# A change to a kernel

A Trainium2 kernel in raw Bass. Each change is traced through the code before it is run; then its result is given, and at the end why.

## The inputs

From the reference program:

~~~python
kernel_name = 'mk_lm_tower_d1_tok_ids1024_r4_d7b0c0'
~~~

The reference program's inputs, by name, type and shape:

~~~text
x: int32 [16, 128]
L0_tok_head_emb: float32 [2500, 256]
L0_tok_head_w: float32 [256, 256]
L0_tok_tail_emb0: float32 [12500, 64]
L0_tok_tail_lin0: float32 [64, 256]
L0_tok_tail_emb1: float32 [32500, 64]
L0_tok_tail_lin1: float32 [64, 256]
L0_tok_tail_emb2: float32 [15000, 16]
L0_tok_tail_lin2: float32 [16, 256]
L0_attn_Wq: float32 [256, 256]
L0_attn_bq: float32 [256]
L0_attn_Wk: float32 [256, 256]
L0_attn_bk: float32 [256]
L0_attn_Wv: float32 [256, 256]
L0_attn_bv: float32 [256]
L0_ffn_w1: float32 [1024, 256]
L0_ffn_conv_w: float32 [1024, 1, 3]
L0_ffn_conv_b: float32 [1024]
L0_ffn_w2: float32 [256, 1024]
~~~

## The kernel

This version passes the check below. Parts that the changes do not touch are left out, as marked.

~~~python
from contextlib import ExitStack
import concourse.bass as bass
from concourse import mybir
ALU = mybir.AluOpType
ACT = mybir.ActivationFunctionType
AX = mybir.AxisListType
F32 = mybir.dt.float32
BF16 = mybir.dt.bfloat16
I32 = mybir.dt.int32
NB = 16
L = 128
D = 256
KC = D // 128
NH = 16
HD = D // NH
NG = 4
GH = NH // NG
GW = GH * L
SV = L + HD
SW = L + 2 * HD
HID = 1024
HC = HID // 128
CUTS = [0, 2500, 15000, 47500, 62500]
WIDTHS = [256, 64, 64, 16]
COLS = [0, 256, 320, 384, 400]
EC = [128, 128, 128, 16]
NITER = 6
LN_EPS = 1e-5
RSQRT_BITS = float(0x5F3759DF - 0x80000000)
FAR = float(1 << 24)
MAGIC = 1.5 * 2.0 ** 23
def lm_tower(nc, tok, head_emb, tail_emb0, tail_emb1, tail_emb2, wcat, wq, wk, wv, bq, bk, bv,
             w1, w2, conv_w, conv_b, out):
    tables = [head_emb, tail_emb0, tail_emb1, tail_emb2]
    with ExitStack() as ctx:
        def sb(name, shape, dt=F32):
            return ctx.enter_context(nc.sbuf_tensor(name, shape, dt))
        def sem(name):
            return ctx.enter_context(nc.semaphore(name))
# ... lines 40 to 58 left out
        ones = sb("ones", [128, 128])
# ... lines 60 to 75 left out
        idx_all = sb("idx_all", [128, NB + 1, 4], I32)
        idx_now = sb("idx_now", [128, 4], I32)
        emb = carve("A", [128, COLS[-1]])
# ... lines 79 to 82 left out
        qT = carve("A", [128, KC, L])
        kT = carve("A", [128, KC, 2, L])
# ... lines 85 to 91 left out
        buf2 = sb("buf2", [128, NG * GH * SW])
        S = buf1[:, :].rearrange("p (j i l) -> p j i l", j=NG, i=GH)
        E = S
# ... lines 95 to 97 left out
        Q = buf2[:, 0:NG * GW].rearrange("p (j i l) -> p j i l", j=NG, i=GH)
# ... lines 99 to 108 left out
        W = carve("B", [128, NG, GH, L])
# ... lines 110 to 128 left out
        pmax = carve("B", [128, L])
        act_q = carve("B", [128, HC, L], BF16)
        bank = [ctx.enter_context(nc.psum_tensor(f"bank{k}", [128, 512], F32)) for k in range(4)]
        pair1 = ctx.enter_context(nc.psum_tensor("pair1", [128, 2, 512], F32))
        one1 = ctx.enter_context(nc.psum_tensor("one1", [128, 512], F32))
        one2 = ctx.enter_context(nc.psum_tensor("one2", [128, 512], F32))
        def front_of(n):
            return pair1[:, 0, :] if isinstance(n, int) and n == 1 else one2
        tok_loaded = sem("tok_loaded")
        wa_loaded = sem("wa_loaded")
        wb_loaded = sem("wb_loaded")
        w1_loaded = sem("w1_loaded")
        w2_loaded = sem("w2_loaded")
        cw_loaded = sem("cw_loaded")
        emb_loaded = sem("emb_loaded")
        ident_ready = sem("ident_ready")
        ones_ready = sem("ones_ready")
        const_steps = sem("const_steps")
        parity_ready = sem("parity_ready")
        idx_steps = sem("idx_steps")
        idx_ready = sem("idx_ready")
        pool_steps = sem("pool_steps")
        embT_ready = sem("embT_ready")
        embT_copied = sem("embT_copied")
# ... lines 153 to 158 left out
        xT_ready = sem("xT_ready")
# ... lines 160 to 164 left out
        scores_ready = sem("scores_ready")
# ... lines 166 to 211 left out
        h_dram = nc.dram_tensor("h_dram", (NB, L, D), F32, kind="Internal").ap()
        def gy_views(b, par, j):
            gy = pair1[:, :, 0:2 * SV].rearrange("p t (a l) -> p t a l", a=2)
            og, oy = (0, L) if par else (HD, 0)
            g = (G_all[:, bass.ds(b * NG + j, 1), :].rearrange("p o (t a l) -> p (o t) a l", t=2, a=2), gy[:, :, :, og:og + L])
            ys = [(Y_all[:, bass.ds(b * D + t * 128 + j * 32, 32)].rearrange("p (a d) -> p a d", a=2), gy[:, t, :, oy:oy + HD])
                  for t in range(2)]
            return g, ys
        block = ctx.enter_context(nc.Block())
        N_WA, N_WB = 2, 6
        IT = NITER - 1
        @block.sync
        def _(sp):
            sp.dma_start(tok_i[:, :], tok).then_inc(tok_loaded, 16)
            sp.dma_start(wcat_sb[:, 0:3, :], wcat[0:384, :].rearrange("(c p) n -> p c n", p=128)).then_inc(wa_loaded, 16)
            sp.dma_start(wcat_sb[0:16, 3, :], wcat[384:400, :]).then_inc(wa_loaded, 16)
            for dst, src in ((wq_sb, wq), (wk_sb, wk), (wv_sb, wv)):
                sp.dma_start(dst[:, :, :], src.rearrange("(c p) n -> p c n", p=128)).then_inc(wb_loaded, 16)
            sp.dma_start(bq_sb[:, :], bq).then_inc(wb_loaded, 16)
            sp.dma_start(bk_sb[:, :], bk).then_inc(wb_loaded, 16)
            sp.dma_start(bv_sb[:, :], bv.partition_broadcast(128)).then_inc(wb_loaded, 16)
            sp.dma_start(cw_sb[:, :, :], conv_w).then_inc(cw_loaded, 16)
            sp.dma_start(cb_sb[:, :], conv_b).then_inc(cw_loaded, 16)
            with sp.Fori(0, NB) as b:
                sp.wait_ge(h_copied, b + 1)
                sp.dma_start(h_dram[bass.ds(b, 1)].rearrange("a l d -> (a l) d"), h_row[:, :]).then_inc(h_stored, 16)
            sp.wait_ge(h_stored, 16 * NB)
            sp.wait_ge(v_copied, NB)
            sp.wait_ge(emb_loaded, 64 * (NB + 1))
            sp.dma_start(w_f.rearrange("p (c n) -> p c n", c=KC), w1.rearrange("(c p) n -> p c n", p=128)).then_inc(w1_loaded, 16)
            sp.wait_ge(w_quantized, 1)
            sp.dma_start(w_f.rearrange("p (c n) -> p c n", c=HC), w2.rearrange("(c p) n -> p c n", p=128)).then_inc(w2_loaded, 16)
            def store(b):
                sp.wait_ge(y_copied, b + 1)
                sp.dma_start(out[bass.ds(b, 1)].rearrange("a l d -> (a l) d"), y_out[:, :]).then_inc(y_stored, 16)
            def load_h(b):
                sp.dma_start(h_in[:, :], h_dram[bass.ds(b, 1)].rearrange("a l d -> (a l) d")).then_inc(h_loaded, 16)
            load_h(0)
            sp.wait_ge(h2_ready, 1)
            load_h(1)
            with sp.Fori(2, NB) as b:
                store(b - 2)
                sp.wait_ge(y_stored, 16 * (b - 1))
                sp.wait_ge(h2_ready, b)
                load_h(b)
            store(NB - 2)
            store(NB - 1)
            sp.wait_ge(y_stored, 16 * NB)
        @block.gpsimd
        def _(pool):
            def prepare(b):
                if not (isinstance(b, int) and b == 0):
                    pool.wait_ge(embT_ready, b)
                nc.gpsimd.tensor_copy(idx_now[:, :], idx_all[:, bass.ds(b, 1), :].rearrange("p a t -> p (a t)")).then_inc(pool_steps, 1)
                nc.gpsimd.memset(emb[:, :], 0.0).then_inc(pool_steps, 1)
                pool.wait_ge(pool_steps, 2 * b + 2)
            def gather(b):
                for t in range(4):
                    nc.gpsimd.indirect_dma_start(
                        out=emb[:, COLS[t]:COLS[t + 1]], out_offset=None, in_=tables[t],
                        in_offset=bass.IndirectOffsetOnAxis(ap=idx_now[:, t:t + 1], axis=0),
                        bounds_check=CUTS[t + 1] - CUTS[t] - 1, oob_is_err=False).then_inc(emb_loaded, 16)
            def divide(b, j):
                pool.wait_ge(rinv_ready, NG * b + j + 1)
                s = S[:, j, :, :]
                nc.gpsimd.tensor_tensor(s, s, rinv[:, j, :].unsqueeze(2).to_broadcast([128, GH, L]), ALU.mult).then_inc(s_ready, 1)
            nc.gpsimd.memset(ones[:, :], 1.0).then_inc(ones_ready, 1)
            nc.gpsimd.memset(ident[:, :], 0.0).then_inc(const_steps, 1)
            pool.wait_ge(const_steps, 1)
            nc.gpsimd.affine_select(out=ident[:, :], in_=ident[:, :], compare_op=ALU.not_equal, fill=1.0, base=0,
                                    pattern=[[-1, 128]], channel_multiplier=1).then_inc(ident_ready, 1)
            pool.wait_ge(idx_ready, 1)
            prepare(0)
            gather(0)
            prepare(1)
            gather(1)
            divide(0, 0)
            prepare(2)
            gather(2)
            def body(b, more=True):
                divide(b, 1)
                divide(b, 2)
                if more:
                    prepare(b + 3)
                divide(b, 3)
                if more:
                    gather(b + 3)
                if not (isinstance(b, int) and b == NB - 1):
                    divide(b + 1, 0)
            with pool.Fori(0, NB - 2) as b:
                body(b)
            body(NB - 2, more=False)
            body(NB - 1, more=False)
            pool.wait_ge(emb_loaded, 64 * (NB + 1))
        @block.tensor
        def _(pe):
            def front_embT(n):
                front = front_of(n)
                pe.wait_ge(emb_loaded, 64 * (n + 1))
                if not (isinstance(n, int) and n < 2):
                    pe.wait_ge(v_copied, n)
                for c in range(4):
                    mm = pe.transpose(front[0:EC[c], c * L:(c + 1) * L], emb[:, c * 128:c * 128 + EC[c]], ident[:, :])
                mm.then_inc(embT_ready, 1)
            def front_h(n):
                front = front_of(n)
                pe.wait_ge(embT_copied, n + 1)
                for c in range(4):
                    mm = pe.matmul(front[:, 0:D], embT[0:EC[c], c, :], wcat_sb[0:EC[c], c, :], start=(c == 0), stop=(c == 3))
                mm.then_inc(h_ready, 1)
            def front_xT(n):
                front = front_of(n)
                pe.wait_ge(xhat_ready, n + 1)
                for c in range(KC):
                    mm = pe.transpose(front[:, c * L:(c + 1) * L], xhat[:, c * 128:(c + 1) * 128], ident[:, :])
                mm.then_inc(xT_ready, 1)
            def front_qk(n):
                front = front_of(n)
                pe.wait_ge(xT_copied, n + 1)
                for m, w in enumerate((wq_sb, wk_sb)):
                    for t in range(KC):
                        o = (m * KC + t) * L
                        for c in range(KC):
                            mm = pe.matmul(front[:, o:o + L], w[:, c, t * 128:(t + 1) * 128], xT[:, c, :],
                                           start=(c == 0), stop=(c == KC - 1))
                mm.then_inc(qk_ready, 1)
            def front_v(n):
                pe.wait_ge(qk_copied, n + 1)
                for c in range(KC):
                    mm = pe.matmul(one2[:, 0:D], xT[:, c, :], wv_sb[:, c, :], start=(c == 0), stop=(c == KC - 1))
                mm.then_inc(v_ready, 1)
            def scores(n, t=None):
                if t in (None, 0):
                    pe.wait_ge(qk_copied, n + 1)
                    if not (isinstance(n, int) and n == 0):
                        pe.wait_ge(exp_ready, NG * n)
                for t in range(KC) if t is None else (t,):
                    for j in range(NG):
                        r = slice(32 * j, 32 * j + 32)
                        mm = pe.matmul(bank[j][:, t * 2 * L:(t + 1) * 2 * L], qT[r, t, :],
                                       kT[r, t, :, :].rearrange("p a l -> p (a l)"), start=True, stop=True)
                        if t == KC - 1:
                            mm.then_inc(scores_ready, 1)
            def transpose_s(b, j):
                pe.wait_ge(s_ready, NG * b + j + 1)
                if j > 0:
                    pe.wait_ge(st_copied, NG * b + j)
                for i in range(GH):
                    mm = pe.transpose(one1[:, i * L:(i + 1) * L], S[:, j, i, :], ident[:, :])
                mm.then_inc(st_ready, 1)
            def gram(b, par, j):
                pe.wait_ge(st_copied, NG * b + j + 1)
                if j in (1, 2):
                    pe.wait_ge(gy_copied_a, 2 * b + j)
                elif j == 3:
                    pe.wait_ge(gy_copied_v, 2 * b + 1)
                elif not (isinstance(b, int) and b == 0):
                    pe.wait_ge(gy_copied_v, 2 * b)
                for i in range(GH):
                    t, a = i // 2, i % 2
                    mm = pe.matmul(pair1[:, t, a * SV:(a + 1) * SV], stv[:, j, i, HD:HD + L],
                                   stv[:, j, i, par * HD:par * HD + SV], start=True, stop=True)
                mm.then_inc(gy_ready, 1)
            pe.wait_ge(ident_ready, 1)
            front_embT(0)
            pe.wait_ge(wa_loaded, 16 * N_WA)
            front_h(0)
            front_embT(1)
            front_xT(0)
            front_h(1)
            pe.wait_ge(wb_loaded, 16 * N_WB)
            front_qk(0)
            scores(0)
            front_v(0)
            front_xT(1)
            front_qk(1)
            def body(b, par, ahead=True):
                n = b + 2
                last = isinstance(b, int) and b == NB - 1
                transpose_s(b, 0)
                if not last:
                    front_v(b + 1)
                transpose_s(b, 1)
                gram(b, par, 0)
                if ahead:
                    front_embT(n)
                transpose_s(b, 2)
                if ahead:
                    front_h(n)
                gram(b, par, 1)
                if not last:
                    scores(b + 1, 0)
                transpose_s(b, 3)
                gram(b, par, 2)
                if ahead:
                    front_xT(n)
                if not last:
                    scores(b + 1, 1)
                if ahead:
                    front_qk(n)
                gram(b, par, 3)
            with pe.Fori(0, NB - 2, 2) as b:
                body(b, 0)
                body(b + 1, 1)
            body(NB - 2, 0, ahead=False)
            body(NB - 1, 1, ahead=False)
            pe.wait_ge(c_steps, 2)
            pe.transpose(one2[0:1, 0:128], cmax[:, 1:2], ident[:, :]).then_inc(ct_ready, 1)
            pe.wait_ge(ones_ready, 1)
            pe.wait_ge(c_steps, 5)
            pe.matmul(one2[:, 128:129], ones[0:1, :], cone[0:1, 2:3], start=True, stop=True).then_inc(cb_ready, 1)
            def q_step(b, it, g):
                if it == 0:
                    pe.wait_ge(e0_ready, NG * b + g + 1)
                    if not (isinstance(b, int) and b == 0):
                        pe.wait_ge(e6_copied, NG * (b - 1) + g + 1)
                else:
                    pe.wait_ge(e_copied, NG * (IT * b + it - 1) + g + 1)
                for i in range(GH):
                    mm = pe.matmul(bank[g][:, i * L:(i + 1) * L], E[:, g, i, :], E[:, g, i, :], start=True, stop=True)
                mm.then_inc(q_ready, 1)
            def p_step(b, it, g):
                pe.wait_ge(w_ready, NG * (NITER * b + it) + g + 1)
                for i in range(GH):
                    mm = pe.matmul(bank[g][:, i * L:(i + 1) * L], Q[:, g, i, :], W[:, g, i, :], start=True, stop=True)
                mm.then_inc(e_ready if it < IT else e6_ready, 1)
            def head_cols(g, i):
                o = (i // 2) * 128 + g * 32 + (i % 2) * HD
                return o
            def ey_step(b, k):
                g = k // 2
                if k % 2 == 0:
                    pe.wait_ge(e6_copied, NG * b + g + 1)
                for i in (2 * (k % 2), 2 * (k % 2) + 1):
                    o = head_cols(g, i)
                    mm = pe.matmul(one1[:, o:o + HD], E6[:, g, i, :], Y_all[:, bass.ds(b * D + o, HD)], start=True, stop=True)
                if k == 7:
                    mm.then_inc(ey_ready, 1)
            def ff_inputs(f):
                pe.wait_ge(a_ready, f + 1)
                aT_ps = one2[:, 0:KC * L // 2].bitcast(BF16)
                for c in range(KC):
                    mm = pe.transpose(aT_ps[:, c * L:(c + 1) * L], a_q[:, c * 128:(c + 1) * 128], ident_b[:, :])
                mm.then_inc(aT_ready, 1)
                pe.matmul(one1[:, 256:256 + L], ones[:, :], diag[:, 0, :], start=True, stop=True).then_inc(g1_ready, 1)
            def ff_hidden(f):
                pe.wait_ge(aT_copied, f + 1)
                for c in range(HC):
                    for k in range(KC):
                        mm = pe.matmul(pair1[:, c // 4, (c % 4) * L:(c % 4 + 1) * L], w1_q[:, k, c * 128:(c + 1) * 128],
                                       aT[:, k, :], start=(k == 0), stop=(k == KC - 1))
                mm.then_inc(hid_ready, 1)
            def ff_max(f):
                pe.wait_ge(pmax_ready, f + 1)
                pe.transpose(one2[:, 0:128], pmax[:, :], ident[:, :]).then_inc(pmaxT_ready, 1)
            def ff_rows(f):
                pe.wait_ge(s2_ready, f + 1)
                pe.matmul(one2[:, 128:128 + L], ones[:, :], diag[:, 1, :], start=True, stop=True).then_inc(s2row_ready, 1)
            def ff_out(f):
                pe.wait_ge(act_q_ready, f + 1)
                for c in range(HC):
                    mm = pe.matmul(one2[:, 256:512], act_q[:, c, :], w2_q[:, c, :], start=(c == 0), stop=(c == HC - 1))
                mm.then_inc(y_ready, 1)
            def weight_sum(k):
                pe.wait_ge(wq_steps, 5 * k + 1)
                pe.matmul(one2[:, k:k + 1], ones[:, :], wsum[:, k:k + 1], start=True, stop=True).then_inc(wsum_ready, 1)
            def batch(b, ff=True):
                f = b - 1
                for it in range(NITER):
                    for g in range(NG):
                        q_step(b, it, g)
                        if ff and it == 0:
                            ey_step(f, g)
                        if ff and (it, g) == (2, 3):
                            ff_inputs(f)
                        if not ff and it in (2, 4) and g == 0:
                            weight_sum(it // 2 - 1)
                    for g in range(NG):
                        p_step(b, it, g)
                        if ff and it == 0:
                            ey_step(f, NG + g)
                        if ff and (it, g) == (2, 0):
                            ff_hidden(f)
                        if ff and (it, g) == (4, 1):
                            ff_max(f)
                        if ff and (it, g) == (4, 3):
                            ff_rows(f)
                        if ff and (it, g) == (5, 3):
                            ff_out(f)
# ... lines 501 to 511 left out
        def _(sc):
            def embT_copy(n):
                front = front_of(n)
                sc.wait_ge(embT_ready, n + 1)
                sc.activation(embT[:, 0:3, :], front[:, 0:3 * L].rearrange("p (c l) -> p c l", c=3), ACT.Copy)
                sc.activation(embT[0:16, 3, :], front[0:16, 3 * L:4 * L], ACT.Copy).then_inc(embT_copied, 1)
            def xT_copy(n):
                front = front_of(n)
                sc.wait_ge(xT_ready, n + 1)
                sc.activation(xT[:, :, :], front[:, 0:KC * L].rearrange("p (c l) -> p c l", c=KC), ACT.Copy).then_inc(xT_copied, 1)
            def exps(b, j):
                sc.wait_ge(max_ready, NG * b + j + 1)
                for i in range(GH):
                    ins = sc.activation(S[:, j, i, :], bank[j][:, i * L:(i + 1) * L], ACT.Exp, bias=nmax[:, j, i:i + 1],
                                        accum_out=rsum[:, j, i:i + 1])
                ins.then_inc(exp_ready, 1)
            def st_copy(b, j):
                sc.wait_ge(st_ready, NG * b + j + 1)
                sc.activation(stv[:, j, :, HD:HD + L], one1[:, :].rearrange("p (i l) -> p i l", i=GH), ACT.Copy).then_inc(st_copied, 1)
            def gy_copy_a(b, par, j):
                sc.wait_ge(gy_ready, NG * b + j + 1)
                g, ys = gy_views(b, par, j)
                sc.activation(g[0], g[1], ACT.Copy)
                for y in ys:
                    ins = sc.activation(y[0], y[1], ACT.Copy)
                ins.then_inc(gy_copied_a, 1)
            embT_copy(0)
            embT_copy(1)
            xT_copy(0)
            exps(0, 0)
            exps(0, 1)
            xT_copy(1)
            exps(0, 2)
            def body(b, par, ahead=True):
                n = b + 2
                last = isinstance(b, int) and b == NB - 1
                st_copy(b, 0)
                exps(b, 3)
                st_copy(b, 1)
                if ahead:
                    embT_copy(n)
                st_copy(b, 2)
                gy_copy_a(b, par, 0)
                gy_copy_a(b, par, 1)
                st_copy(b, 3)
                if ahead:
                    xT_copy(n)
                if not last:
                    exps(b + 1, 0)
                    exps(b + 1, 1)
                if not last:
                    exps(b + 1, 2)
            with sc.Fori(0, NB - 2, 2) as b:
                body(b, 0)
                body(b + 1, 1)
            body(NB - 2, 0, ahead=False)
            body(NB - 1, 1, ahead=False)
            sc.wait_ge(e0_ready, 1)
            sc.activation(warm[:, :], ninvc[:, :], ACT.Silu)
            def q_copy(b, it, g):
                sc.wait_ge(q_ready, NG * (NITER * b + it) + g + 1)
                sc.activation(Q[:, g, :, :], bank[g][:, :].rearrange("p (i l) -> p i l", i=GH), ACT.Copy).then_inc(q_copied, 1)
            def e_copy(b, it, g):
                sc.wait_ge(e_ready, NG * (IT * b + it) + g + 1)
                sc.activation(E[:, g, :, :], bank[g][:, :].rearrange("p (i l) -> p i l", i=GH), ACT.Copy, scale=0.25).then_inc(e_copied, 1)
            def e6_copy(b, g):
                sc.wait_ge(e6_ready, NG * b + g + 1)
                sc.activation(E6[:, g, :, :], bank[g][:, :].rearrange("p (i l) -> p i l", i=GH), ACT.Copy, scale=0.25).then_inc(e6_copied, 1)
            def ff_inputs(f):
                sc.wait_ge(aT_ready, f + 1)
                sc.activation(aT[:, :, :], one2[:, 0:KC * L // 2].bitcast(BF16).rearrange("p (c l) -> p c l", c=KC), ACT.Copy).then_inc(aT_copied, 1)
                sc.wait_ge(g1_ready, f + 1)
                sc.activation(rowsc[:, 0, :], one1[:, 256:256 + L], ACT.Copy).then_inc(g1_copied, 1)
            def ff_silu(f, half):
                sc.wait_ge(conv_ready, 2 * f + half + 1)
                a = act[:, 4 * half:4 * half + 4, :]
                ins = sc.activation(a, a, ACT.Silu)
                if half == 1:
                    ins.then_inc(silu_ready, 1)
            def ff_rows(f):
                sc.wait_ge(s2row_ready, f + 1)
                sc.activation(rowsc[:, 1, :], one2[:, 128:128 + L], ACT.Copy).then_inc(s2row_copied, 1)
            def batch(b, ff=True):
                f = b - 1
                for it in range(NITER):
                    for g in range(NG):
                        q_copy(b, it, g)
                        if ff and it == 4 and g < 2:
                            ff_silu(f, g)
                    if ff and it == 2:
                        ff_inputs(f)
                    for g in range(NG):
                        if it < IT:
                            e_copy(b, it, g)
                        else:
                            e6_copy(b, g)
                    if ff and it == 4:
                        ff_rows(f)
# ... lines 610 to 617 left out
        def _(dve):
# ... lines 619 to 629 left out
            dve.memset(idx_all[:, NB, :], int(FAR))
            dve.tensor_tensor(idx_all[:, 0:NB, :].rearrange("p b t -> p t b"), rel_f[:, :, :], neg_f[:, :, :], ALU.max).then_inc(idx_ready, 1)
            dve.wait_ge(ident_ready, 1)
            dve.tensor_reduce(parity[:, 0:1], ident[:, :].rearrange("p (g a d) -> p a g d", a=2, d=HD)[:, 0], AX.XY, ALU.add)
            dve.tensor_reduce(parity[:, 1:2], ident[:, :].rearrange("p (g a d) -> p a g d", a=2, d=HD)[:, 1], AX.XY, ALU.add).then_inc(const_steps, 1)
            dve.tensor_copy(ident_b[:, :], ident[:, :]).then_inc(const_steps, 1)
            dve.wait_ge(const_steps, 3)
            dve.tensor_scalar(parity[:, :], parity[:, :], 0.25, None, ALU.mult).then_inc(parity_ready, 1)
            dve.wait_ge(parity_ready, 1)
            LS = 11
            def rsqrt(var, r, steps, base):
                def then(ins, k):
                    ins.then_inc(steps, 1)
                    dve.wait_ge(steps, base + k)
                v, half, t, y = (r[:, k:k + 1] for k in range(4))
                then(dve.tensor_scalar(v, var, LN_EPS, None, ALU.add), 1)
                dve.tensor_scalar(half, v, 0.5, None, ALU.mult).then_inc(steps, 1)
                then(dve.tensor_scalar(y.bitcast(I32), v.bitcast(I32), -0.5, RSQRT_BITS, ALU.mult, ALU.add), 3)
                for k in range(3):
                    then(dve.tensor_scalar(t, y, y, half, ALU.mult, ALU.mult), 4 + 2 * k)
                    then(dve.tensor_scalar(y, t, 1.5, y, ALU.subtract, ALU.mult), 5 + 2 * k)
            def layernorm(n):
                front = front_of(n)
                dve.wait_ge(h_ready, n + 1)
                if not (isinstance(n, int) and n == 0):
                    dve.wait_ge(h_stored, 16 * n)
                dve.bn_stats(stats[:, :], front[:, 0:D]).then_inc(ln_steps, 1)
                dve.wait_ge(ln_steps, LS * n + 1)
                dve.tensor_copy(h_row[:, :], front[:, 0:D]).then_inc(h_copied, 1)
                dve.bn_aggr(mv[:, :], stats[:, :]).then_inc(ln_steps, 1)
                dve.wait_ge(ln_steps, LS * n + 2)
                rsqrt(mv[:, 1:2], rstd, ln_steps, LS * n + 2)
                dve.tensor_scalar(xhat[:, :], front[:, 0:D], mv[:, 0:1], rstd[:, 3:4], ALU.subtract, ALU.mult).then_inc(xhat_ready, 1)
            def qk_copy(n):
                front = front_of(n)
                dve.wait_ge(qk_ready, n + 1)
                if not (isinstance(n, int) and n == 0):
                    dve.wait_ge(scores_ready, NG * n)
                for t in range(KC):
                    dve.tensor_scalar(qT[:, t, :], front[:, t * L:(t + 1) * L], bq_sb[:, t:t + 1], None, ALU.add)
                for t in range(KC):
                    o = (KC + t) * L
                    ins = dve.scalar_tensor_tensor(
                        out=kT[:, t, :, :], in0=front[:, o:o + L].unsqueeze(1).to_broadcast([128, 2, L]), scalar=bk_sb[:, t:t + 1],
                        in1=parity[:, :].unsqueeze(2).to_broadcast([128, 2, L]), op0=ALU.add, op1=ALU.mult)
                ins.then_inc(qk_copied, 1)
            def v_copy(n, par):
                o = par * (HD + L)
                dve.wait_ge(v_ready, n + 1)
                if not (isinstance(n, int) and n < 2):
                    dve.wait_ge(gy_ready, NG * (n - 1))
                for t in range(KC):
                    src = one2[:, t * 128:(t + 1) * 128].rearrange("p (j a d) -> p j a d", j=NG, a=2)
                    bias = bv_sb[:, t * 128:(t + 1) * 128].rearrange("p (j a d) -> p j a d", j=NG, a=2)
                    ins = dve.tensor_tensor(stv[:, :, 2 * t:2 * t + 2, o:o + HD], src, bias, ALU.add)
                ins.then_inc(v_copied, 1)
            def rowmax(b, j):
                dve.wait_ge(scores_ready, NG * b + j + 1)
                dve.tensor_reduce(nmax[:, j, :], bank[j][:, :].rearrange("p (i l) -> p i l", i=GH), AX.X, ALU.max, negate=True).then_inc(max_ready, 1)
            def recip(b, j):
                dve.wait_ge(exp_ready, NG * b + j + 1)
                dve.reciprocal(rinv[:, j, :], rsum[:, j, :]).then_inc(rinv_ready, 1)
            def colsum(b, j):
                dve.wait_ge(st_copied, NG * b + j + 1)
                dve.tensor_reduce(colsums[:, bass.ds(b * NG + j, 1), :].rearrange("p a i -> p (a i)"), stv[:, j, :, HD:HD + L], AX.X, ALU.add).then_inc(colsum_ready, 1)
            def gy_copy_v(b, par, j):
                dve.wait_ge(gy_ready, NG * b + j + 1)
                g, ys = gy_views(b, par, j)
                dve.tensor_copy(g[0], g[1])
                for y in ys:
                    ins = dve.tensor_copy(y[0], y[1])
                ins.then_inc(gy_copied_v, 1)
            layernorm(0)
            layernorm(1)
            dve.wait_ge(wb_loaded, 16 * N_WB)
            qk_copy(0)
            for j in range(NG):
                rowmax(0, j)
            v_copy(0, 0)
            recip(0, 0)
            recip(0, 1)
            qk_copy(1)
            def body(b, par, ahead=True):
                n = b + 2
                last = isinstance(b, int) and b == NB - 1
                recip(b, 2)
                if not last:
                    v_copy(b + 1, 1 - par)
                colsum(b, 0)
                recip(b, 3)
                colsum(b, 1)
                if ahead:
                    layernorm(n)
                colsum(b, 2)
                if not last:
                    for j in range(NG):
                        rowmax(b + 1, j)
                    recip(b + 1, 0)
                gy_copy_v(b, par, 2)
                if not last:
                    recip(b + 1, 1)
                if ahead:
                    qk_copy(n)
                gy_copy_v(b, par, 3)
                colsum(b, 3)
            with dve.Fori(0, NB - 2, 2) as b:
                body(b, 0)
                body(b + 1, 1)
            body(NB - 2, 0, ahead=False)
            body(NB - 1, 1, ahead=False)
            dve.wait_ge(colsum_ready, NB * NG)
            dve.tensor_reduce(cmax[:, 0:1], colsums[:, :, :], AX.XY, ALU.max).then_inc(c_steps, 1)
            dve.wait_ge(c_steps, 1)
            dve.tensor_copy(cmax[:, 1:2], cmax[:, 0:1]).then_inc(c_steps, 1)
            dve.wait_ge(ct_ready, 1)
            dve.tensor_reduce(cone[0:1, 0:1], one2[0:1, 0:128], AX.X, ALU.max).then_inc(c_steps, 1)
            dve.wait_ge(c_steps, 3)
            dve.reciprocal(cone[0:1, 1:2], cone[0:1, 0:1]).then_inc(c_steps, 1)
            dve.wait_ge(c_steps, 4)
            dve.tensor_scalar(cone[0:1, 2:3], cone[0:1, 1:2], -1.0, None, ALU.mult).then_inc(c_steps, 1)
            dve.wait_ge(cb_ready, 1)
            dve.tensor_copy(ninvc[:, :], one2[:, 128:129]).then_inc(c_steps, 1)
            dve.wait_ge(c_steps, 6)
            def e0(b, g):
                if isinstance(b, int) and b == 0:
                    dve.wait_ge(st_ready, NB * NG)
                else:
                    dve.wait_ge(q_ready, NG * (NITER * (b - 1) + IT) + g + 1)
                dve.scalar_tensor_tensor(
                    out=E[:, g, :, :], in0=G_all[:, bass.ds(b * NG + g, 1), :].rearrange("p o (i l) -> p (o i) l", i=GH),
                    scalar=ninvc[:, 0:1], in1=ident[:, :].unsqueeze(1).to_broadcast([128, GH, L]),
                    op0=ALU.mult, op1=ALU.add).then_inc(e0_ready, 1)
            for g in range(NG):
                e0(0, g)
            def weight_abs(k):
                dve.wait_ge((w1_loaded, w2_loaded)[k], 16)
                dve.tensor_reduce(wsum[:, k:k + 1], w_f, AX.X, ALU.add, apply_absolute_value=True).then_inc(wq_steps, 1)
            def weight_quant(k):
                dst = (w1_q, w2_q)[k].rearrange("p c n -> p (c n)")
                dve.wait_ge(wsum_ready, k + 1)
                dve.tensor_scalar(wmean[:, k:k + 1], one2[:, k:k + 1], 1.0 / (D * HID), 1e-5, ALU.mult, ALU.max).then_inc(wq_steps, 1)
# ... lines 771 to 776 left out
                dve.wait_ge(wq_steps, 5 * k + 5)
                dve.tensor_scalar(dst, w_f, MAGIC, None, ALU.subtract).then_inc(w_quantized, 1)
            def w_step(b, it, g):
                dve.wait_ge(q_copied, NG * (NITER * b + it) + g + 1)
                if it > 0:
                    dve.wait_ge(e_ready, NG * (IT * b + it - 1) + g + 1)
                elif not (isinstance(b, int) and b == 0):
                    dve.wait_ge(e6_ready, NG * (b - 1) + g + 1)
                dve.scalar_tensor_tensor(out=W[:, g, :, :], in0=E[:, g, :, :], scalar=3.0, in1=Q[:, g, :, :],
                                         op0=ALU.mult, op1=ALU.add).then_inc(w_ready, 1)
            def attention_out(b):
                dve.wait_ge(h_loaded, 16 * (b + 1))
                if not (isinstance(b, int) and b == 0):
                    dve.wait_ge(y_copied, b)
                dve.tensor_tensor(h2[:, :], h_in[:, :], Y_all[:, bass.ds(b * D, D)], ALU.add).then_inc(res_steps, 1)
                dve.wait_ge(ey_ready, b + 1)
                dve.wait_ge(res_steps, b + 1)
                dve.tensor_tensor(h2[:, :], h2[:, :], one1[:, 0:D], ALU.subtract).then_inc(h2_ready, 1)
            FS = 29
            def step(ins):
                ins.then_inc(f_steps, 1)
            def done(f, k):
                dve.wait_ge(f_steps, FS * f + k)
            def ff_stats(f):
                dve.wait_ge(h2_ready, f + 1)
                step(dve.bn_stats(stats2[:, :], h2[:, :]))
                done(f, 1)
                dve.memset(hid[:, :, 0:1], 0.0)
                dve.memset(hid[:, :, L + 1:L + 2], 0.0)
                step(dve.bn_aggr(mv2[:, :], stats2[:, :]))
            def ff_norm(f):
                done(f, 2)
                rsqrt(mv2[:, 1:2], rstd2, f_steps, FS * f + 2)
                step(dve.tensor_scalar(xh2[:, :], h2[:, :], mv2[:, 0:1], rstd2[:, 3:4], ALU.subtract, ALU.mult))
# ... lines 811 to 818 left out
            def ff_absmax(f):
                done(f, 12)
                step(dve.tensor_reduce(amax[:, 0:1], xh2[:, :], AX.X, ALU.max, apply_absolute_value=True))
                done(f, 13)
                ff_scale(f, 0, 14)
            def ff_round(f):
                step(dve.tensor_scalar(xh2[:, :], xh2[:, :], ascale[:, 0:1], 127.0, ALU.mult, ALU.min))
                done(f, 18)
                step(dve.tensor_scalar(xh2[:, :], xh2[:, :], -128.0, MAGIC, ALU.max, ALU.add))
                dve.tensor_scalar(diag[:, 0, :], ident[:, :], adeq[:, 0:1], None, ALU.mult)
                done(f, 19)
                dve.tensor_scalar(a_q[:, :], xh2[:, :], MAGIC, None, ALU.subtract).then_inc(a_ready, 1)
            def ff_dequant(f, half):
                if half == 0:
                    dve.wait_ge(hid_ready, f + 1)
                    dve.wait_ge(g1_copied, f + 1)
                step(dve.tensor_tensor(hid[:, 4 * half:4 * half + 4, 1:L + 1], pair1[:, half, :].rearrange("p (c l) -> p c l", c=4),
                                       rowsc[:, 0, :].unsqueeze(1).to_broadcast([128, 4, L]), ALU.mult))
# ... lines 837 to 852 left out
            def ff_pmax(f):
                dve.wait_ge(silu_ready, f + 1)
                dve.tensor_reduce(pmax[:, :], act[:, :, :].rearrange("p c l -> p l c"), AX.X, ALU.max, apply_absolute_value=True).then_inc(pmax_ready, 1)
            def ff_scale2(f):
                dve.wait_ge(pmaxT_ready, f + 1)
                step(dve.tensor_reduce(amax[:, 1:2], one2[:, 0:128], AX.X, ALU.max, apply_absolute_value=True))
                done(f, 24)
                ff_scale(f, 1, 25)
                dve.tensor_scalar(diag[:, 1, :], ident[:, :], ascale[:, 1:2], None, ALU.mult).then_inc(s2_ready, 1)
            def ff_quant2(f, k):
                if k == 0:
# ... lines 864 to 871 left out
            def ff_out(f):
                dve.wait_ge(y_ready, f + 1)
                if isinstance(f, int) and f == NB - 1:
                    dve.wait_ge(y_stored, 16 * f)
                else:
                    dve.wait_ge(h_loaded, 16 * (f + 2))
                dve.scalar_tensor_tensor(out=y_out[:, :], in0=one2[:, 256:512], scalar=adeq[:, 1:2], in1=h2[:, :],
                                         op0=ALU.mult, op1=ALU.add).then_inc(y_copied, 1)
            def batch(b, ff=True, last=False):
                f = b - 1
                for it in range(NITER):
                    for g in range(NG):
                        w_step(b, it, g)
                        if not ff:
                            continue
                        if (it, g) == (0, 3):
                            attention_out(f)
                        if (it, g) == (1, 0):
                            ff_stats(f)
                        if (it, g) == (1, 3):
                            ff_norm(f)
                            ff_absmax(f)
                            ff_round(f)
                        if (it, g) == (2, 3):
                            ff_dequant(f, 0)
                            ff_dequant(f, 1)
                            ff_conv(f, 0, 0)
                            ff_conv(f, 0, 1)
                            ff_conv(f, 1, 0)
                        if (it, g) == (3, 2):
                            ff_conv(f, 1, 1)
                        if (it, g) == (3, 3):
                            ff_conv(f, 2, 0)
                            ff_conv(f, 2, 1)
                        if (it, g) == (4, 1):
                            ff_pmax(f)
                        if (it, g) == (4, 3):
                            ff_scale2(f)
                        if it == 5 and g > 0:
                            ff_quant2(f, g - 1)
                    if not ff and it in (1, 3):
                        weight_abs(it // 2)
                    if not ff and it in (2, 4):
                        weight_quant(it // 2 - 1)
                if not last:
                    dve.wait_ge(w_ready, NG * (NITER * b + IT) + NG)
                    for g in range(NG):
                        e0(b + 1, g)
                if ff:
                    ff_out(f)
            dve.wait_ge(h_stored, 16 * NB)
            dve.wait_ge(emb_loaded, 64 * (NB + 1))
            batch(0, ff=False)
            with dve.Fori(1, NB - 1) as b:
                batch(b)
            batch(NB - 1, last=True)
            f = NB - 1
            attention_out(f)
# ... lines 930 to 943 left out
def kernel(x, L0_tok_head_emb, L0_tok_head_w, L0_tok_tail_emb0, L0_tok_tail_lin0, L0_tok_tail_emb1, L0_tok_tail_lin1,
# ... lines 945 to 962 left out
    for name, v in arrays.items():
        v = np.ascontiguousarray(v)
        sent[f"in_{name}"] = v
        args.append(nc.dram_tensor(f"in_{name}", v.shape, mybir.dt.from_np(v.dtype), kind="ExternalInput").ap())
    args.append(nc.dram_tensor("out_0", (NB, L, D), F32, kind="ExternalOutput").ap())
# ... lines 968 to 971 left out
~~~

## The check

Each version is built for the chip and then run in the instruction-level simulator with its race detector on. The run must end, and the outputs must be finite and agree with the reference within bounds. A version can fail by a data race, a semaphore race, a deadlock, NaN or inf, wrong values, a read of memory that it has not written, or a refusal by the build. The simulator fills memory that was never written with NaN and refuses most reads of bytes that still belong to an earlier tile.

## Change 1, to the kernel above

~~~diff
--- before.py
+++ after.py
@@ -25,6 +25,7 @@
 COLS = [0, 256, 320, 384, 400]
 EC = [128, 128, 128, 16]
 NITER = 6
+WARM = 36
 LN_EPS = 1e-5
 RSQRT_BITS = float(0x5F3759DF - 0x80000000)
 FAR = float(1 << 24)
@@ -132,6 +133,8 @@
         pair1 = ctx.enter_context(nc.psum_tensor("pair1", [128, 2, 512], F32))
         one1 = ctx.enter_context(nc.psum_tensor("one1", [128, 512], F32))
         one2 = ctx.enter_context(nc.psum_tensor("one2", [128, 512], F32))
+        def emb_of(n):
+            return buf2[:, 0:COLS[-1]] if isinstance(n, int) and n == 1 else emb
         def front_of(n):
             return pair1[:, 0, :] if isinstance(n, int) and n == 1 else one2
         tok_loaded = sem("tok_loaded")
@@ -260,16 +263,17 @@
         @block.gpsimd
         def _(pool):
             def prepare(b):
-                if not (isinstance(b, int) and b == 0):
-                    pool.wait_ge(embT_ready, b)
+                pool.wait_ge(embT_ready, 1 if isinstance(b, int) else b)
                 nc.gpsimd.tensor_copy(idx_now[:, :], idx_all[:, bass.ds(b, 1), :].rearrange("p a t -> p (a t)")).then_inc(pool_steps, 1)
                 nc.gpsimd.memset(emb[:, :], 0.0).then_inc(pool_steps, 1)
-                pool.wait_ge(pool_steps, 2 * b + 2)
+                pool.wait_ge(pool_steps, 2 * b)
             def gather(b):
+                dst = emb_of(b)
+                idx = idx_all[:, b, :] if isinstance(b, int) and b < 2 else idx_now[:, :]
                 for t in range(4):
                     nc.gpsimd.indirect_dma_start(
-                        out=emb[:, COLS[t]:COLS[t + 1]], out_offset=None, in_=tables[t],
-                        in_offset=bass.IndirectOffsetOnAxis(ap=idx_now[:, t:t + 1], axis=0),
+                        out=dst[:, COLS[t]:COLS[t + 1]], out_offset=None, in_=tables[t],
+                        in_offset=bass.IndirectOffsetOnAxis(ap=idx[:, t:t + 1], axis=0),
                         bounds_check=CUTS[t + 1] - CUTS[t] - 1, oob_is_err=False).then_inc(emb_loaded, 16)
             def divide(b, j):
                 pool.wait_ge(rinv_ready, NG * b + j + 1)
@@ -280,14 +284,15 @@
             pool.wait_ge(const_steps, 1)
             nc.gpsimd.affine_select(out=ident[:, :], in_=ident[:, :], compare_op=ALU.not_equal, fill=1.0, base=0,
                                     pattern=[[-1, 128]], channel_multiplier=1).then_inc(ident_ready, 1)
+            for n in range(2):
+                nc.gpsimd.memset(emb_of(n)[:, :], 0.0).then_inc(pool_steps, 1)
             pool.wait_ge(idx_ready, 1)
-            prepare(0)
+            pool.wait_ge(pool_steps, 2)
             gather(0)
-            prepare(1)
             gather(1)
-            divide(0, 0)
             prepare(2)
             gather(2)
+            divide(0, 0)
             def body(b, more=True):
                 divide(b, 1)
                 divide(b, 2)
@@ -306,7 +311,7 @@
         @block.tensor
         def _(pe):
             def front_embT(n):
-                front = front_of(n)
+                front, emb = front_of(n), emb_of(n)
                 pe.wait_ge(emb_loaded, 64 * (n + 1))
                 if not (isinstance(n, int) and n < 2):
                     pe.wait_ge(v_copied, n)
@@ -340,18 +345,17 @@
                 for c in range(KC):
                     mm = pe.matmul(one2[:, 0:D], xT[:, c, :], wv_sb[:, c, :], start=(c == 0), stop=(c == KC - 1))
                 mm.then_inc(v_ready, 1)
-            def scores(n, t=None):
-                if t in (None, 0):
+            def scores(n, t, groups=range(NG)):
+                if t == 0 and groups[0] == 0:
                     pe.wait_ge(qk_copied, n + 1)
                     if not (isinstance(n, int) and n == 0):
                         pe.wait_ge(exp_ready, NG * n)
-                for t in range(KC) if t is None else (t,):
-                    for j in range(NG):
-                        r = slice(32 * j, 32 * j + 32)
-                        mm = pe.matmul(bank[j][:, t * 2 * L:(t + 1) * 2 * L], qT[r, t, :],
-                                       kT[r, t, :, :].rearrange("p a l -> p (a l)"), start=True, stop=True)
-                        if t == KC - 1:
-                            mm.then_inc(scores_ready, 1)
+                for j in groups:
+                    r = slice(32 * j, 32 * j + 32)
+                    mm = pe.matmul(bank[j][:, t * 2 * L:(t + 1) * 2 * L], qT[r, t, :],
+                                   kT[r, t, :, :].rearrange("p a l -> p (a l)"), start=True, stop=True)
+                    if t == KC - 1:
+                        mm.then_inc(scores_ready, 1)
             def transpose_s(b, j):
                 pe.wait_ge(s_ready, NG * b + j + 1)
                 if j > 0:
@@ -372,18 +376,22 @@
                     mm = pe.matmul(pair1[:, t, a * SV:(a + 1) * SV], stv[:, j, i, HD:HD + L],
                                    stv[:, j, i, par * HD:par * HD + SV], start=True, stop=True)
                 mm.then_inc(gy_ready, 1)
+            pe.wait_ge(ones_ready, 1)
+            for _ in range(WARM):
+                pe.matmul(bank[0][:, 0:128], ones[:, :], ones[:, :], start=True, stop=True)
             pe.wait_ge(ident_ready, 1)
             front_embT(0)
             pe.wait_ge(wa_loaded, 16 * N_WA)
             front_h(0)
             front_embT(1)
+            front_h(1)
             front_xT(0)
-            front_h(1)
             pe.wait_ge(wb_loaded, 16 * N_WB)
             front_qk(0)
-            scores(0)
             front_v(0)
             front_xT(1)
+            scores(0, 0)
+            scores(0, 1)
             front_qk(1)
             def body(b, par, ahead=True):
                 n = b + 2
@@ -392,6 +400,9 @@
                 if not last:
                     front_v(b + 1)
                 transpose_s(b, 1)
+                if not ahead and not last:
+                    scores(b + 1, 0)
+                    scores(b + 1, 1)
                 gram(b, par, 0)
                 if ahead:
                     front_embT(n)
@@ -399,15 +410,14 @@
                 if ahead:
                     front_h(n)
                 gram(b, par, 1)
-                if not last:
+                if ahead:
                     scores(b + 1, 0)
                 transpose_s(b, 3)
                 gram(b, par, 2)
                 if ahead:
+                    scores(b + 1, 1, range(0, 2))
                     front_xT(n)
-                if not last:
-                    scores(b + 1, 1)
-                if ahead:
+                    scores(b + 1, 1, range(2, 4))
                     front_qk(n)
                 gram(b, par, 3)
             with pe.Fori(0, NB - 2, 2) as b:
@@ -417,7 +427,6 @@
             body(NB - 1, 1, ahead=False)
             pe.wait_ge(c_steps, 2)
             pe.transpose(one2[0:1, 0:128], cmax[:, 1:2], ident[:, :]).then_inc(ct_ready, 1)
-            pe.wait_ge(ones_ready, 1)
             pe.wait_ge(c_steps, 5)
             pe.matmul(one2[:, 128:129], ones[0:1, :], cone[0:1, 2:3], start=True, stop=True).then_inc(cb_ready, 1)
             def q_step(b, it, g):
@@ -484,7 +493,7 @@
                             ey_step(f, g)
                         if ff and (it, g) == (2, 3):
                             ff_inputs(f)
-                        if not ff and it in (2, 4) and g == 0:
+                        if not ff and it in (2, 4) and g == 3:
                             weight_sum(it // 2 - 1)
                     for g in range(NG):
                         p_step(b, it, g)
@@ -538,29 +547,42 @@
             embT_copy(0)
             embT_copy(1)
             xT_copy(0)
+            xT_copy(1)
             exps(0, 0)
             exps(0, 1)
-            xT_copy(1)
             exps(0, 2)
             def body(b, par, ahead=True):
                 n = b + 2
                 last = isinstance(b, int) and b == NB - 1
+                if last:
+                    exps(b, 3)
                 st_copy(b, 0)
-                exps(b, 3)
+                if not last:
+                    exps(b, 3)
                 st_copy(b, 1)
                 if ahead:
                     embT_copy(n)
-                st_copy(b, 2)
-                gy_copy_a(b, par, 0)
-                gy_copy_a(b, par, 1)
-                st_copy(b, 3)
-                if ahead:
+                    st_copy(b, 2)
+                    gy_copy_a(b, par, 0)
+                    gy_copy_a(b, par, 1)
+                    st_copy(b, 3)
                     xT_copy(n)
-                if not last:
                     exps(b + 1, 0)
                     exps(b + 1, 1)
-                if not last:
                     exps(b + 1, 2)
+                elif not last:
+                    gy_copy_a(b, par, 0)
+                    exps(b + 1, 0)
+                    st_copy(b, 2)
+                    gy_copy_a(b, par, 1)
+                    exps(b + 1, 1)
+                    st_copy(b, 3)
+                    exps(b + 1, 2)
+                else:
+                    gy_copy_a(b, par, 0)
+                    st_copy(b, 2)
+                    gy_copy_a(b, par, 1)
+                    st_copy(b, 3)
             with sc.Fori(0, NB - 2, 2) as b:
                 body(b, 0)
                 body(b + 1, 1)
@@ -703,25 +725,33 @@
             layernorm(1)
             dve.wait_ge(wb_loaded, 16 * N_WB)
             qk_copy(0)
+            v_copy(0, 0)
             for j in range(NG):
                 rowmax(0, j)
-            v_copy(0, 0)
             recip(0, 0)
+            qk_copy(1)
             recip(0, 1)
-            qk_copy(1)
             def body(b, par, ahead=True):
                 n = b + 2
                 last = isinstance(b, int) and b == NB - 1
                 recip(b, 2)
                 if not last:
                     v_copy(b + 1, 1 - par)
-                colsum(b, 0)
+                if not last:
+                    colsum(b, 0)
                 recip(b, 3)
+                if last:
+                    colsum(b, 0)
+                if not ahead and not last:
+                    for j in range(NG):
+                        rowmax(b + 1, j)
                 colsum(b, 1)
                 if ahead:
                     layernorm(n)
+                if not ahead and not last:
+                    recip(b + 1, 0)
                 colsum(b, 2)
-                if not last:
+                if ahead:
                     for j in range(NG):
                         rowmax(b + 1, j)
                     recip(b + 1, 0)
@@ -730,6 +760,8 @@
                     recip(b + 1, 1)
                 if ahead:
                     qk_copy(n)
+                if last:
+                    return
                 gy_copy_v(b, par, 3)
                 colsum(b, 3)
             with dve.Fori(0, NB - 2, 2) as b:
@@ -737,6 +769,7 @@
                 body(b + 1, 1)
             body(NB - 2, 0, ahead=False)
             body(NB - 1, 1, ahead=False)
+            colsum(NB - 1, 3)
             dve.wait_ge(colsum_ready, NB * NG)
             dve.tensor_reduce(cmax[:, 0:1], colsums[:, :, :], AX.XY, ALU.max).then_inc(c_steps, 1)
             dve.wait_ge(c_steps, 1)
@@ -761,6 +794,7 @@
                     op0=ALU.mult, op1=ALU.add).then_inc(e0_ready, 1)
             for g in range(NG):
                 e0(0, g)
+            gy_copy_v(NB - 1, 1, 3)
             def weight_abs(k):
                 dve.wait_ge((w1_loaded, w2_loaded)[k], 16)
                 dve.tensor_reduce(wsum[:, k:k + 1], w_f, AX.X, ALU.add, apply_absolute_value=True).then_inc(wq_steps, 1)
~~~

### Trace

1. Hunks in order.
- `WARM = 36` is a new constant.
- `emb_of(n)` gives `buf2[:, 0:400]` for the integer 1 and `emb` otherwise.
- Pool: `prepare` waits on `embT_ready` 1 for an integer argument and on `pool_steps` 2b. `gather` takes its indices from `idx_all` for 0 and 1. Two memsets move ahead of the `idx_ready` wait. The two gathers are issued together, and `divide(0, 0)` moves after `gather(2)`.
- PE: `front_embT` reads `emb_of(n)`, `scores` gains `groups`, and 36 warm matmuls go to `bank[0]`. `front_h(1)` moves before `front_xT(0)`, and `scores(0, ...)` moves after `front_xT(1)`. Scores are re-placed in the body, the `ones_ready` wait is earlier, and `weight_sum` runs at g == 3.
- ACT: `xT_copy(1)` is earlier, and the last two bodies are reordered.
- DVE: `v_copy(0, 0)` and `qk_copy(1)` are earlier, the tail `rowmax`/`recip`/`colsum` calls are reordered, and `gy_copy_v(NB - 1, 1, 3)` comes after the `e0` calls.

2. Pool step counts. The two hoisted memsets raise `pool_steps` to 2, and `wait_ge(pool_steps, 2)` precedes `gather(0)`. `prepare(2)` adds two, giving 4 = 2·2. `prepare(3)` in body(0) reaches 6 = 2·3, and `prepare(15)` in body(12) reaches 30. The counts agree.

3. Can the early memset hit bytes still used by the token index computation? `carve` and the temporaries `rel_f` and `neg_f` are in left-out lines, so their placement is unknown. Nothing is concluded from this.

4. Does anything overwrite the second buffer too early? `buf2` columns 0:400 are read by `front_embT(1)`. The first printed later writer that could overlap is `v_copy(0, 0)` into `stv`, behind `wait_ge(v_ready, 1)`. `front_v(0)` stands after `front_embT(1)` on PE, and matmuls complete in program order. That wait therefore covers the read.

5. Counting on `emb_loaded`. `gather(0)` and `gather(1)` are now eight DMAs in flight on one semaphore, and PE waits for 64. Formerly `prepare(1)` held `gather(1)` behind `embT_ready` 1. The Trainium skill's DMA page says that two in-flight DMAs sharing a semaphore can fill each other's count. Increments of `gather(1)` may therefore help to reach 64 while part of `gather(0)` is missing. `gather(2)` stands in the same relation to the wait for 128, since `prepare(2)` waits only for `embT_ready` 1. All of these DMAs are issued from Pool. This is a real hazard on the chip. Whether it is reported depends on how the detector treats the increments of one issuing queue.

6. PE prologue and the single buffer `xhat`. The new order is `front_embT(0)`, `front_h(0)`, `front_embT(1)`, `front_h(1)`, `front_xT(0)`.
- Reader: `front_xT(0)` waits for `xhat_ready` 1, then transposes `xhat[:, c * 128:(c + 1) * 128]` twice and raises `xT_ready` to 1.
- Writer: DVE `layernorm(1)` ends in `dve.tensor_scalar(xhat[:, :], ...)`.
- Waits in `layernorm(1)`: `h_ready` 2, `h_stored` 16, and its own `ln_steps` 12, 13 and onwards.

Does any of these imply that `front_xT(0)` is finished? `h_ready` 2 is raised by the last matmul of `front_h(1)`. In the old order that matmul followed `front_xT(0)`, so `h_ready` 2 proved both transposes complete. Now it precedes them. `h_stored` 16 comes from the SP store of `h_row`, which depends only on `h_copied` 1. `ln_steps` is raised only by DVE. No wait on `xT_ready` or `xT_copied` exists in `layernorm`.

DVE may thus write batch 1 into `xhat` while PE still reads batch 0, or before it has read it. Nothing orders the pair in either direction. `xhat_ready` 1 orders only the first write before the first read.

7. Do other trips share this? In body(b), `layernorm(b + 2)` waits for `h_ready` b + 3, from `front_h(b + 2)`. `front_xT(b + 1)` stood in the preceding body, or in the prologue for b = 0, so it is earlier on PE. A middle trip such as b = 6 has `front_xT(7)` in body(5), before `front_h(8)`. Only `layernorm(1)` loses its order.

8. Rest of the prologue. `embT_copy(1)` waits for `embT_ready` 2, which follows `front_h(0)` on PE, so `embT` is free. `front_xT(1)` follows `front_qk(0)` and `front_v(0)`, so `xT_copy(1)` may overwrite `xT`. `front_qk(1)` writes `pair1` behind `xT_copied` 2. `qk_copy(1)` waits for `scores_ready` 4, so `qT` and `kT` have been read. The chain qk_copy(0), v_copy(0), front_xT(1), scores(0), rowmax, exps(0, 0), recip(0, 0) has no cycle.

9. Warm matmuls: `ones` is covered by `ones_ready`, and `bank[0]` has no other user before `scores(0, 0)` on the same engine. Operands are fp32 of 128 by 128 with a 128-column output, which is legal.

10. Tail, b = 14. `scores(15, 0)` waits for `qk_copied` 16 from body(13) and `exp_ready` 60. ACT issues `exps(14, 3)` right after `st_copy(14, 0)`, so 60 is reachable. `exps(15, 0)` and `exps(15, 1)` overwrite parts of `S` whose transposes precede those scores on PE. `exps(15, 2)` comes after `st_copy(14, 3)`, hence after `transpose_s(14, 2)`. `recip(14, 3)` precedes `rowmax(15, j)`, so `rsum` is free too.

11. `gy_copy_v(15, 1, 3)` after `e0(0, g)`: it waits for `gy_ready` 64 and writes slices of `G_all` and `Y_all` for batch 15, while `e0(0, g)` reads batch 0. `pair1` is next written by `ff_hidden` much later. `weight_sum` at g == 3 still precedes the p steps, and its `wq_steps` come from DVE work after the previous iteration. No cycle arises.

12. Weighing. The `xhat` conflict rests wholly on printed waits and holds on every schedule as an unordered write against a read. The shared count on `emb_loaded` lies earlier in time, but its report depends on the treatment of DMAs from one queue. The forecast is a data race on `xhat` between `layernorm(1)` on DVE and `front_xT(0)` on PE, with the semaphore race as the second candidate.

Verdict before the run: it fails with a data race (chance of passing: 8 in 100).

### Result

The version failed with a semaphore race.

~~~text
SemaphoreRace: PE (I-283) waits for semaphore $106 emb_loaded >= 64, which can be met by Pool (I-132) (incremented it to 16), Pool (I-135) (incremented it to 32), Pool (I-138) (incremented it to 48), Pool (I-141) (incremented it to 64) and also by Pool (I-144) (incremented it to 80), Pool (I-147) (incremented it to 96), Pool (I-150) (incremented it to 112), Pool (I-153) (incremented it to 128): on hardware the wait may pass after either.
~~~

## Trying a fix

Step 5 found this: PE's I-283 is the wait of 64 in `front_embT(0)`; Pool's I-132 to I-141 are `gather(0)`, and I-144 to I-153 are `gather(1)`, reaching 128. `gather(1)` needs its own semaphore. Step 6's unordered `xhat` pair is mended by a wait in `layernorm(1)`.

~~~diff
--- before.py
+++ after.py
@@ -145,4 +145,5 @@
         cw_loaded = sem("cw_loaded")
         emb_loaded = sem("emb_loaded")
+        emb1_loaded = sem("emb1_loaded")
         ident_ready = sem("ident_ready")
         ones_ready = sem("ones_ready")
@@ -241,5 +242,5 @@
             sp.wait_ge(h_stored, 16 * NB)
             sp.wait_ge(v_copied, NB)
-            sp.wait_ge(emb_loaded, 64 * (NB + 1))
+            sp.wait_ge(emb_loaded, 64 * NB)
             sp.dma_start(w_f.rearrange("p (c n) -> p c n", c=KC), w1.rearrange("(c p) n -> p c n", p=128)).then_inc(w1_loaded, 16)
             sp.wait_ge(w_quantized, 1)
@@ -270,4 +271,5 @@
             def gather(b):
                 dst = emb_of(b)
+                loaded = emb1_loaded if isinstance(b, int) and b == 1 else emb_loaded
                 idx = idx_all[:, b, :] if isinstance(b, int) and b < 2 else idx_now[:, :]
                 for t in range(4):
@@ -275,5 +277,5 @@
                         out=dst[:, COLS[t]:COLS[t + 1]], out_offset=None, in_=tables[t],
                         in_offset=bass.IndirectOffsetOnAxis(ap=idx[:, t:t + 1], axis=0),
-                        bounds_check=CUTS[t + 1] - CUTS[t] - 1, oob_is_err=False).then_inc(emb_loaded, 16)
+                        bounds_check=CUTS[t + 1] - CUTS[t] - 1, oob_is_err=False).then_inc(loaded, 16)
             def divide(b, j):
                 pool.wait_ge(rinv_ready, NG * b + j + 1)
@@ -308,10 +310,13 @@
             body(NB - 2, more=False)
             body(NB - 1, more=False)
-            pool.wait_ge(emb_loaded, 64 * (NB + 1))
+            pool.wait_ge(emb_loaded, 64 * NB)
         @block.tensor
         def _(pe):
             def front_embT(n):
                 front, emb = front_of(n), emb_of(n)
-                pe.wait_ge(emb_loaded, 64 * (n + 1))
+                if isinstance(n, int) and n == 1:
+                    pe.wait_ge(emb1_loaded, 64)
+                else:
+                    pe.wait_ge(emb_loaded, 64 if isinstance(n, int) else 64 * n)
                 if not (isinstance(n, int) and n < 2):
                     pe.wait_ge(v_copied, n)
@@ -682,4 +687,6 @@
                 dve.wait_ge(ln_steps, LS * n + 2)
                 rsqrt(mv[:, 1:2], rstd, ln_steps, LS * n + 2)
+                if isinstance(n, int) and n == 1:
+                    dve.wait_ge(xT_ready, 1)
                 dve.tensor_scalar(xhat[:, :], front[:, 0:D], mv[:, 0:1], rstd[:, 3:4], ALU.subtract, ALU.mult).then_inc(xhat_ready, 1)
             def qk_copy(n):
@@ -955,5 +962,5 @@
                     ff_out(f)
             dve.wait_ge(h_stored, 16 * NB)
-            dve.wait_ge(emb_loaded, 64 * (NB + 1))
+            dve.wait_ge(emb_loaded, 64 * NB)
             batch(0, ff=False)
             with dve.Fori(1, NB - 1) as b:
~~~

`emb_loaded` now counts gathers 0, 2, 3 to 16, so PE needs 64·n from n = 2 and the end is 64·NB. `gather(2)` follows `embT_ready` 1, hence PE's first wait; each later gather follows its predecessor's reader. The `xT_ready` wait makes no cycle, since `front_xT(0)` needs only `xhat_ready` 1. What remains is the risk of a hidden conflict from the early memsets over left-out temporaries, or in the reordered tail. Chance of passing: 85 in 100.

The patched version passed the check.

The pass confirms that the separate count clears the reported race, though the patched version was not run on a chip. The patch cures that fault and keeps `gather(0)` and `gather(1)` issued together. It gives up only the freedom of `layernorm(1)` to write `xhat` before `front_xT(0)` is done, an order that the data needs. No run tested that hunk alone, so its need rests on the printed waits.

## Why change 1 failed

The rule comes from the Trainium skill's page "DMA: Bandwidth & Descriptors": two DMAs in flight on one semaphore can fill each other's count, so each in-flight slot needs its own.

Before the change, `prepare(1)` stood between the gathers and waited for `embT_ready` 1, which PE raises only after its wait for 64. A chip could be harmed: PE could transpose `emb` with rows missing. That page observed such stale reads on trn2.

The trace in hindsight. Step 5 found the cause, and step 12 ranked it wrongly. Step 12 called the shared count "earlier in time", then put `xhat` first because the report "depends on the treatment of DMAs from one queue". That left open whether one issuing queue orders completions. The same DMA page denies it.

Step 5's note on the wait for 128 holds: `prepare(2)` now waits for 1 where it waited for 2, so `gather(2)` could fill in for `gather(1)`. The separate semaphore removes that too.

Step 6's second fault stands by the printed code, though no run shows it. The patched version does not have it, since it adds `dve.wait_ge(xT_ready, 1)` before the write of `xhat`.

To carry over. When a change lets a second group of DMAs issue before the wait on the first group's semaphore has passed, check whether both groups increment that semaphore. One issuing queue does not order their completions. A wait for less than the total of both groups is then a semaphore race, unless the second group's increments are ordered after that wait or after the increments that it counted, for example because the issuer itself waits for the first group's full count.
